# Conditioned residual layers: gathered weights, gated MLP with adapters, split float32

A Trainium2 kernel in raw Bass, and a series of changes to it. Each change is traced through the code, then its result is given.

The kernel pushes 16 sample pairs, in four groups of four, through a gathered per-sample layer, a gated MLP with per-sample low-rank adapters, a low-rank-adapted linear layer and a second gathered layer, with the first two residual sums kept in `X1`. Most float32 matmul operands are split into a high part written by ACT and a low part written by the vector engine, and PE sums three products in PSUM. The first block walks hidden tiles as steps t, sixteen per group, with `turn` for steps 0 and 1 of a later group and `inner` for the rest; layer 0 and the adapter input of the next group are interleaved there. Pool gathers rows and copies adapter columns in chunks of two steps through a ring of four slots. Counting semaphores order producers and consumers across the engines, and a second block runs the last two layers.

## The inputs

The reference program's inputs, by name, type and shape:

~~~text
x: float32 [32, 64, 512]
itok_B_0_7: int32 [32]
fside_8xS_0: float32 [8, 64]
itok_B_0_6: int32 [32]
itok_B_1_198: int32 [32]
L0_cond_weights: float32 [8, 64, 64]
L1_cond_Wg: float32 [512, 2048]
L1_cond_Wu: float32 [512, 2048]
L1_cond_Wd: float32 [2048, 512]
L1_cond_Ag: float32 [8, 512, 16]
L1_cond_Bg: float32 [8, 16, 2048]
L1_cond_Au: float32 [8, 512, 16]
L1_cond_Bu: float32 [8, 16, 2048]
L1_cond_Ad: float32 [8, 2048, 16]
L1_cond_Bd: float32 [8, 16, 512]
L2_cond_W: float32 [512, 512]
L2_cond_A: float32 [8, 16, 512]
L2_cond_Bm: float32 [8, 512, 16]
L2_cond_scalings: float32 [8]
L3_cond_weights: float32 [200, 64, 64]
~~~

## The kernel

This version passes the check below. Parts that the changes do not touch are left out, as marked.

~~~python
import concourse.bass as bass
from concourse import mybir
from contextlib import ExitStack
def conditioned_residual_stack(nc, x, idx_a, bias0, idx_b, idx_c, w0, wg, wu, wd, ag, bg, au, bu, ad, bd,
                               w2, a2, b2, scal2, w3, out):
    f32, r32, i32 = mybir.dt.float32, mybir.dt.float32r, mybir.dt.int32
    u32 = mybir.dt.uint32
    ALU = mybir.AluOpType
    ACT = mybir.ActivationFunctionType
    X = mybir.AxisListType.X
    SAMPLES, POS, FEAT = x.shape
    HIDDEN = wg.shape[1]
    ADAPTERS, _, RANK = ag.shape
    P = 128
    PAIRS = SAMPLES // 2
    GP = 4
    GROUPS = PAIRS // GP
    TOK = GP * P
    KT = FEAT // P
    FT = HIDDEN // P
    SLOTS = ADAPTERS * RANK
    T = GROUPS * FT
# ... lines 23 to 30 left out
    with ctx:
        def sb(name, shape, dt=f32, stack=ctx):
            return stack.enter_context(nc.sbuf_tensor(name, shape, dt))
        def sem(name):
            return ctx.enter_context(nc.semaphore(name))
        bank = [ctx.enter_context(nc.psum_tensor(f"bank{i}", [P, 512], f32)) for i in range(8)]
# ... lines 37 to 41 left out
        XT = sb("XT", [P, 2, KT, 2 * TOK], r32)
        DS, DQ = 4, GP // 2
        HALF = DS * RANK
        assert 2 * HALF == P
        AGU = sb("AGU", [P, 2, DQ, KT, P], r32)
# ... lines 47 to 49 left out
        UT = sb("UT", [P, 2, 2 * TOK], r32, early)
        ad_raw = sb("ad_raw", [P, FT, SLOTS], f32, early)
        BDS = sb("BDS", [P, DQ, 2, FEAT], r32, early)
        GU = 2 * KT * P
        DMAS = 3
        NB = 2 * KT + 2 * DQ
        BSTEPS, RING = 2, 4
        CHUNKS = T // BSTEPS
# ... lines 58 to 64 left out
        def later(n, least):
            return not isinstance(n, int) or n >= least
        def load_weights(eng, f, s):
            g2 = stage[s][:, 0:GU].rearrange("p (j k f) -> p j k f", j=2, k=KT)
            cols = ds(f * P, P)
            for j, w in enumerate((wg, wu)):
                eng.dma_start(g2[:, j, :, :], w.rearrange("(k p) f -> p k f", p=P)[:, :, cols]).then_inc(s_wload[s], 16)
            eng.dma_start(stage[s][:, GU:GU + FEAT], wd[cols, :]).then_inc(s_wload[s], 16)
        def parts(s, slot):
            return ((stage[s][:, 0:GU].rearrange("p (n f) -> p n f", f=P), slice(0, 2 * KT)),
                    (braw[:, ds(slot, 1), :, s * P:(s + 1) * P].rearrange("p a n f -> p (a n) f"), slice(2 * KT, NB)))
        def gu_high(act, t, s, n, slot):
            (w, wn), (b, bn) = parts(s, slot)
            act.wait_ge(s_wload[s], 16 * DMAS * (n + 1))
            if later(t, 2):
                act.wait_ge(s_up, t - 1)
            nc.scalar.activation(gu[s][:, 0, wn, :], w, ACT.Copy)
            act.wait_ge(s_bload, 16 * 2 * DQ * (n + 1))
            nc.scalar.activation(gu[s][:, 0, bn, :], b, ACT.Copy).then_inc(s_guh, 1)
        def gu_low(dve, t, s, slot):
            dve.wait_ge(s_guh, t + 1)
            for src, at in parts(s, slot):
                last = nc.vector.tensor_tensor(gu[s][:, 1, at, :], src, gu[s][:, 0, at, :].bitcast(f32), ALU.subtract)
            last.then_inc(s_gul, 1)
# ... lines 89 to 105 left out
        naptf = sb("naptf", [P, ADAPTERS], f32, early)
        beq = sb("beq", [P, PAIRS, ADAPTERS], f32, early)
        bias = sb("bias", [P, PAIRS], f32, early)
        raws = sb("raws", [P, KT * FEAT], f32, early)
        agu_raw = raws[:, 0:2 * KT * SLOTS].rearrange("p (j k n) -> p j k n", j=2, k=KT)
        w0raw = raws[:, 2 * KT * SLOTS:].rearrange("p (a d) -> p a d", d=POS)
        assert 2 * KT * SLOTS + PAIRS * POS == KT * FEAT and SLOTS * KT == FEAT
        w0bd = [sb(f"w0bd{s}", [P, 2, P], r32, early) for s in range(2)]
        x1s = [sb(f"x1s{s}", [P, FEAT], f32, early) for s in range(2)]
        hid = [sb(f"hid{s}", [P, TOK], f32, early) for s in range(2)]
        assert DQ == 2 and KT * P == FEAT == TOK
        s_idx = [sem(f"s_idx{n}") for n in range(3)]
        s_small, s_tab, s_tab2, s_dch, s_pch = (sem(n) for n in
            ("s_small", "s_tab", "s_tab2", "s_dch", "s_pch"))
        s_boffs, s_sel = sem("s_boffs"), sem("s_sel")
        s_adsel, s_asel, s_ah, s_al = sem("s_adsel"), sem("s_asel"), sem("s_ah"), sem("s_al")
        s_bdload, s_bdh, s_bdl, s_moves = sem("s_bdload"), sem("s_bdh"), sem("s_bdl"), sem("s_moves")
        s_consts, s_ident, s_offs = sem("s_consts"), sem("s_ident"), sem("s_offs")
        s_zero = sem("s_zero")
        s_xload = [sem(f"s_xload{p}") for p in range(GP)]
        s_xrest = sem("s_xrest")
        s_xkept = [sem(f"s_xkept{s}") for s in range(2)]
        s_w0first = [sem(f"s_w0first{p}") for p in range(GP)]
        s_w0 = [sem(f"s_w0_{s}") for s in range(2)]
        s_w3 = sem("s_w3")
        s_xh, s_w0h, s_xsplit, s_l0, s_x1 = sem("s_xh"), sem("s_w0h"), sem("s_xsplit"), sem("s_l0"), sem("s_x1")
        s_tr, s_xth, s_xtl, s_u, s_um, s_uh, s_ul = (sem(n) for n in
            ("s_tr", "s_xth", "s_xtl", "s_u", "s_um", "s_uh", "s_ul"))
        LORA = 1 + GP // 2
        DTOK = TOK // DQ
# ... lines 136 to 144 left out
        s_gate, s_silu, s_hid, s_hh, s_hl, s_down = (sem(n) for n in
            ("s_gate", "s_silu", "s_hid", "s_hh", "s_hl", "s_down"))
        s_tt, s_th, s_tl = sem("s_tt"), sem("s_th"), sem("s_tl")
        w2_raw = raws[:, :].rearrange("p (k f) -> p k f", k=KT)
        a2_raw = x1s[0]
        b2_raw = x1s[1][:, :].rearrange("p (k n) -> p k n", k=KT)
        W2T = XT[:, :, :, 0:FEAT]
        A2T = AGU[:, :, 0, :, :]
        B2T = AGU[:, :, 1, :, :].rearrange("p a k f -> p a (k f)")
        TABS = KT + 2
        tab = [(W2T[:, :, n, :], [w2_raw[:, k, n * P:(n + 1) * P] for k in range(KT)]) for n in range(KT)]
        tab.append((A2T.rearrange("p a k f -> p a (k f)"), [a2_raw[:, k * P:(k + 1) * P] for k in range(KT)]))
        tab.append((B2T, [b2_raw[:, k, :] for k in range(KT)]))
        tab_bank = [bank[7], bank[0], bank[7], bank[0], bank[1], bank[7]]
        assert TOK == FEAT
        s_udm, s_udh, s_udl, s_lb, s_x2 = (sem(n) for n in ("s_udm", "s_udh", "s_udl", "s_lb", "s_x2"))
        x2s = [xh[s].bitcast(f32) for s in range(2)]
        c_x2 = [sem(f"c_x2_{s}") for s in range(2)]
        with nc.Block() as block:
            @block.sync
            def _(sp):
                def load_idx(n, v):
                    sp.dma_start(idx[:, n, :], v.partition_broadcast(P)).then_inc(s_idx[n], 16)
                def load_x(p):
                    sp.dma_start(X1[:, p, :], x_pairs[p * P:(p + 1) * P, :]).then_inc(s_xload[p], 16)
                def keep(p, s):
                    sp.wait_ge(s_x1, p + 1)
                    sp.dma_start(X1[:, ds(p, 1), :], x1s[s][:, :]).then_inc(s_xkept[s], 16)
                def load(t, f, s):
                    sp.wait_ge(s_wdl, t - 1)
                    sp.wait_ge(s_gul, t - 1)
                    load_weights(sp, f, s)
                def inner(t0, p0=None):
                    if p0 is None:
                        with sp.Fori(1, FT // 2) as i:
# ... lines 180 to 222 left out
                for s in range(2):
                    sp.wait_ge(s_xkept[s], 16 * PAIRS // 2)
                sp.wait_ge(s_x2, 1)
                sp.wait_ge(s_bdl, GROUPS)
                for s in range(2):
                    sp.dma_start(x2s[s][:, :, :], X1[:, 2 * s:2 * s + 2, :]).then_inc(c_x2[s], 16)
            @block.gpsimd
            def _(pool):
                nc.gpsimd.iota(row_i[:, 0:1], [[0, 1]], base=0, channel_multiplier=1).then_inc(s_consts, 1)
                nc.gpsimd.iota(lane[:, :], [[0, PAIRS]], base=0, channel_multiplier=1).then_inc(s_consts, 1)
                nc.gpsimd.iota(napt[:, :], [[1, ADAPTERS]], base=0, channel_multiplier=0).then_inc(s_consts, 1)
                nc.gpsimd.memset(ident[:, :], 0.0).then_inc(s_pch, 1)
                pool.wait_ge(s_pch, 1)
                nc.gpsimd.affine_select(out=ident[:, :], in_=ident[:, :], compare_op=ALU.not_equal, fill=1.0, base=0,
# ... lines 237 to 239 left out
                rows3 = w3.rearrange("n c d -> (n c) d")
                def gather_w0(p):
                    s = p % 2
                    if p >= GP + 2:
                        pool.wait_ge(s_w0[s], 16 * (p // 2 - GP // 2))
                    nc.gpsimd.indirect_dma_start(
                        w0raw[:, p, :], None, rows0,
                        bass.IndirectOffsetOnAxis(offs[:, 0, p:p + 1].bitcast(u32), 0)).then_inc(
                            s_w0first[p] if p < GP else s_w0[s], 16)
                def gather_b(c):
                    if c >= RING:
                        pool.wait_ge(s_gul, BSTEPS * (c - RING + 1))
                    if c >= 1:
                        pool.wait_ge(s_bload, 16 * 2 * DQ * c)
                    g, f = c * BSTEPS // FT, c * BSTEPS % FT
                    for j, rows in enumerate((bg_rows, bu_rows)):
                        for q in range(DQ):
                            nc.gpsimd.indirect_dma_start(
                                braw[:, c % RING, DQ * j + q, :], None, rows,
                                bass.IndirectOffsetOnAxis(boffs[:, DQ * g + q:DQ * g + q + 1].bitcast(u32), 0),
                                element_offset=f * P).then_inc(s_bload, 16)
                def adapters(g):
                    return [nc.gpsimd.value_load(idx[0:1, 0, n:n + 1], min_val=0, max_val=ADAPTERS - 1) * RANK
                            for n in range(2 * GP * g, 2 * GP * (g + 1))]
                def select_ad(c, cols):
                    if c >= RING:
                        pool.wait_ge(s_wdl, BSTEPS * (c - RING + 1))
                    f = c * BSTEPS % FT
                    for n, col in enumerate(cols):
                        last = nc.gpsimd.tensor_copy(
                            adsel[:, c % RING, :, n // DS, n % DS * RANK:(n % DS + 1) * RANK],
                            ad_raw[:, f:f + BSTEPS, ds(col, RANK)])
                    last.then_inc(s_adsel, 1)
                def select_a(g, cols):
                    if g >= 1:
                        pool.wait_ge(s_tr, GP * (g + 1))
                        for s in range(2):
                            pool.wait_ge(s_xkept[s], 16 * GP * (g + 1) // 2)
                    for n, col in enumerate(cols):
                        raw = (x1s if g >= 1 else hid)[n // DS][:, :].rearrange("p (k m) -> p k m", k=KT)
                        for j in range(2):
                            at = j * HALF + n % DS * RANK
                            last = nc.gpsimd.tensor_copy(raw[:, :, at:at + RANK], agu_raw[:, j, :, ds(col, RANK)])
                    last.then_inc(s_asel, 1)
                def gather_bd(g):
                    pool.wait_ge(s_al, min(g + 2, GROUPS))
                    if g >= 1:
                        pool.wait_ge(s_bdl, g)
                    for q in range(DQ):
                        nc.gpsimd.indirect_dma_start(
                            x1s[q][:, :], None, bd_rows,
                            bass.IndirectOffsetOnAxis(boffs[:, DQ * g + q:DQ * g + q + 1].bitcast(u32), 0)).then_inc(s_bdload, 16)
                for p in range(GP):
                    gather_w0(p)
                pool.wait_ge(s_boffs, 1)
                gather_b(0)
                pool.wait_ge(s_idx[0], 16)
                cols = adapters(0)
                pool.wait_ge(s_tab, 16 * 2 * KT)
                select_a(0, cols)
                for p in range(GP, PAIRS):
                    gather_w0(p)
                pool.wait_ge(s_tab2, 16 * ADAPTERS)
                select_ad(0, cols)
                for c in range(1, RING):
                    gather_b(c)
                    select_ad(c, cols)
                pool.wait_ge(s_offs, 2)
                for p in range(PAIRS):
                    nc.gpsimd.indirect_dma_start(
                        w3raw[:, p, :], None, rows3,
                        bass.IndirectOffsetOnAxis(offs[:, 1, p:p + 1].bitcast(u32), 0)).then_inc(s_w3, 16)
                per_group = FT // BSTEPS
                for c in range(RING, CHUNKS):
                    g = c // per_group
                    if c % per_group == per_group - 1 and g + 1 < GROUPS:
                        next_cols = adapters(g + 1)
                        select_a(g + 1, next_cols)
                    if c % per_group == 0:
                        cols = next_cols
                    if c % per_group == 2 and g >= 1:
                        gather_bd(g - 1)
                    if c == CHUNKS - RING + 2:
                        gather_bd(g)
                    gather_b(c)
                    select_ad(c, cols)
                pool.wait_ge(s_bdload, 16 * DQ * GROUPS)
                pool.wait_ge(s_w3, 16 * PAIRS)
            @block.scalar
            def _(act):
                act.dma_start(scal[:, :], scal2.partition_broadcast(P)).then_inc(s_small, 16)
                with nc.allow_non_contiguous_dma(reason="512 values, once"):
                    for s in range(2):
                        act.dma_start(biasT[s * POS:(s + 1) * POS, :], bias0.rearrange("n d -> d n")).then_inc(s_small, 16)
                def x_high(p, s):
                    if not later(p, GP):
                        act.wait_ge(s_xload[p], 16)
                    if later(p, 2):
                        act.wait_ge(s_l0, p - 1)
                    nc.scalar.activation(xh[s][:, 0, :], X1[:, ds(p, 1), :].rearrange("p a t -> p (a t)"), ACT.Copy).then_inc(s_xh, 1)
                def w0_high(p, s, n):
                    if later(p, GP):
                        act.wait_ge(s_w0[s], 16 * (n + 1 - GP // 2))
                    else:
                        act.wait_ge(s_w0first[p], 16)
                    for h in range(2):
                        last = nc.scalar.activation(w0bd[s][h * POS:(h + 1) * POS, 0, h * POS:(h + 1) * POS],
                                                    w0raw[h * POS:(h + 1) * POS, ds(p, 1), :], ACT.Copy)
                    last.then_inc(s_w0h, 1)
                def xt_high(p, col, bank):
                    act.wait_ge(s_tr, p + 1)
                    nc.scalar.activation(XT[:, 0, :, ds(col, P)],
                                         bank[:, :].rearrange("p (k t) -> p k t", k=KT), ACT.Copy).then_inc(s_xth, 1)
                def a_high(g):
                    act.wait_ge(s_asel, g + 1)
                    if later(g, 1):
                        act.wait_ge(s_u, g)
                    for q in range(DQ):
                        last = nc.scalar.activation(AGU[:, 0, q, :, :].rearrange("p k m -> p (k m)"),
                                                    (x1s if later(g, 1) else hid)[q][:, :], ACT.Copy)
                    last.then_inc(s_ah, 1)
                def bd_high(g):
                    act.wait_ge(s_bdload, 16 * DQ * (g + 1))
                    if later(g, 1):
                        act.wait_ge(s_lb, g)
                    for q in range(DQ):
                        last = nc.scalar.activation(BDS[:, q, 0, :], x1s[q][:, :], ACT.Copy)
                    last.then_inc(s_bdh, 1)
                def u_high(g):
                    act.wait_ge(s_u, g + 1)
                    nc.scalar.activation(us[:, 0, :], psA[:, :], ACT.Copy).then_inc(s_uh, 1)
                def wd_high(t, s, n, slot):
                    act.wait_ge(s_adsel, n + 1)
# ... lines 373 to 377 left out
                def silu(t, s):
                    act.wait_ge(s_gate, t + 1)
                    if later(t, 2):
                        act.wait_ge(s_hl, t - 1)
                    nc.scalar.activation(hid[s][:, :], psG[:, :], ACT.Silu).then_inc(s_silu, 1)
                def hid_high(t, s):
                    act.wait_ge(s_hid, t + 1)
                    if later(t, 2):
                        act.wait_ge(s_down, t - 1)
                    nc.scalar.activation(hs[s][:, 0, :], hid[s][:, :], ACT.Copy).then_inc(s_hh, 1)
                def rest(t, s, n, before):
                    wd_high(t - 1, 1 - s, n + s - 1, before)
                    silu(t - 1, 1 - s)
                def step(t, s, n, slot, before):
                    gu_high(act, t, s, n, slot)
                    rest(t, s, n, before)
                def ud_high(g):
                    act.wait_ge(s_udm, g + 1)
                    if later(g, 1):
                        act.wait_ge(s_lb, g)
                    nc.scalar.activation(uds[:, 0, :], udc[:, :], ACT.Copy).then_inc(s_udh, 1)
                def inner(t0, n0, g=None, cn=None):
                    def plain(i, s, slot, before):
                        step(t0 + 2 * i + s, s, n0 + i, slot, before)
                        hid_high(t0 + 2 * i + s - 1, 1 - s)
                    if g is None:
# ... lines 404 to 407 left out
                        for s in range(2):
                            plain(RING, s, 0, 0 if s else RING - 1)
                        act.wait_ge(s_bdl, GROUPS)
                        act.dma_start(a2_raw[:, :], a2.rearrange("n r f -> (n r) f")).then_inc(s_tab, 16)
                        for k in range(KT):
# ... lines 413 to 416 left out
                                plain(i, s, i - RING, i - RING + s - 1)
                        return
                    with act.Fori(1, LORA) as i:
                        for s in range(2):
                            p = GP * g + 2 * i + s - 2
                            x_high(p, s)
                            w0_high(p, s, GP // 2 * g + i - 1)
                            plain(i, s, i, i + s - 1)
                            xt_high(p, cn + (2 * i + s - 2) * P, psA)
                    for j in range(2):
                        for s in range(2):
                            plain(LORA + j, s, (LORA + j) % RING, (LORA + j + s - 1) % RING)
                            if (j, s) == (0, 0):
                                a_high(g)
                            if (j, s) == (0, 1):
                                u_high(g)
                    with act.Fori(LORA + 2, 2 * RING) as i:
                        for s in range(2):
                            plain(i, s, i - RING, i - RING + s - 1)
                act.wait_ge(s_zero, 2)
                for p in range(2):
                    x_high(p, p)
                for p in range(2):
                    w0_high(p, p, 0)
                x_high(2, 0)
                w0_high(2, 0, 1)
# ... lines 443 to 453 left out
                silu(0, 0)
                hid_high(0, 0)
                act.wait_ge(s_xrest, 16 * (GROUPS - 1))
                inner(0, 0, 1, TOK)
                def turn(g):
                    t0, n0 = FT * g, FT // 2 * g
                    step(t0, 0, n0, 0, RING - 1)
                    hid_high(t0 - 1, 1)
                    gu_high(act, t0 + 1, 1, n0, 0)
                    bd_high(g - 1)
                    ud_high(g - 1)
                    rest(t0 + 1, 1, n0, 0)
                    hid_high(t0, 0)
                with act.Fori(1, GROUPS - 1) as g:
                    turn(g)
                    inner(FT * g, FT // 2 * g, g + 1, (g - 1) * TOK)
                act.wait_ge(s_xsplit, PAIRS)
                act.wait_ge(s_asel, GROUPS)
                act.dma_start(w2_raw, w2.rearrange("(k p) f -> p k f", p=P)).then_inc(s_tab, 16)
                turn(GROUPS - 1)
                inner(FT * (GROUPS - 1), FT // 2 * (GROUPS - 1))
                wd_high(T - 1, 1, T // 2 - 1, RING - 1)
                silu(T - 1, 1)
                hid_high(T - 1, 1)
                def table_high(n):
                    act.wait_ge(s_tt, n + 1)
                    nc.scalar.activation(tab[n][0][:, 0, :], tab_bank[n][:, :], ACT.Copy).then_inc(s_th, 1)
                for n in range(3):
                    table_high(n)
# ... lines 483 to 486 left out
            def _(dve):
# ... lines 488 to 496 left out
                def offsets(j, n):
# ... lines 498 to 503 left out
                    link(shifted)
                    nc.vector.tensor_tensor(offs[:, j, :], offs[:, j, :], lane[:, :], ALU.add).then_inc(s_offs, 1)
                def rows_of_ranks():
                    link(nc.vector.tensor_scalar(row_i[:, 1:2], row_i[:, 0:1], RANK.bit_length() - 1, None, ALU.logical_shift_right))
# ... lines 508 to 544 left out
                def x_low(p, s):
# ... lines 546 to 552 left out
                    last.then_inc(s_xsplit, 1)
                def x1(p, s, n, bank):
                    dve.wait_ge(s_l0, p + 1)
                    if later(p, 2):
                        dve.wait_ge(s_tr, p - 1)
                        dve.wait_ge(s_xkept[s], 16 * n)
                    nc.vector.scalar_tensor_tensor(out=x1s[s][:, :], in0=bank[:, :], scalar=bias[:, ds(p, 1)],
                                                   in1=X1[:, ds(p, 1), :].rearrange("p a t -> p (a t)"),
                                                   op0=ALU.add, op1=ALU.add).then_inc(s_x1, 1)
                def xt_low(p, col, bank):
                    dve.wait_ge(s_xth, p + 1)
                    nc.vector.tensor_tensor(XT[:, 1, :, ds(col, P)],
                                            bank[:, :].rearrange("p (k t) -> p k t", k=KT),
                                            XT[:, 0, :, ds(col, P)].bitcast(f32), ALU.subtract).then_inc(s_xtl, 1)
                def a_low(g):
                    dve.wait_ge(s_ah, g + 1)
                    for q in range(DQ):
                        last = nc.vector.tensor_tensor(AGU[:, 1, q, :, :].rearrange("p k m -> p (k m)"),
                                                       (x1s if later(g, 1) else hid)[q][:, :],
                                                       AGU[:, 0, q, :, :].rearrange("p k m -> p (k m)").bitcast(f32),
                                                       ALU.subtract)
                    last.then_inc(s_al, 1)
                def bd_low(g):
                    dve.wait_ge(s_bdh, g + 1)
                    for q in range(DQ):
                        last = nc.vector.tensor_tensor(BDS[:, q, 1, :], x1s[q][:, :], BDS[:, q, 0, :].bitcast(f32),
                                                       ALU.subtract)
                    last.then_inc(s_bdl, 1)
                def u_low(g):
                    dve.wait_ge(s_uh, g + 1)
                    nc.vector.tensor_tensor(us[:, 1, :], psA[:, :], us[:, 0, :].bitcast(f32),
                                            ALU.subtract).then_inc(s_ul, 1)
                def u_own(g, j, c, bank):
                    dve.wait_ge(s_sel, 2 * g + j + 1)
                    nc.vector.tensor_tensor(UT[:, j, ds(c, TOK)].rearrange("p (q n t) -> p q n t", q=DQ, n=DS),
                                            bank[:, :].rearrange("p (q n t) -> p q n t", q=DQ, n=DS),
                                            own[:, :].unsqueeze(1).unsqueeze(3).to_broadcast([P, DQ, DS, POS]),
                                            ALU.mult).then_inc(s_um, 1)
# ... lines 591 to 596 left out
                def gated(t, s):
                    dve.wait_ge(s_up, t + 1)
                    dve.wait_ge(s_silu, t + 1)
                    nc.vector.tensor_tensor(hid[s][:, :], psUp[:, :], hid[s][:, :], ALU.mult).then_inc(s_hid, 1)
                def hid_low(t, s):
                    dve.wait_ge(s_hh, t + 1)
# ... lines 603 to 613 left out
                def x2(g):
                    dve.wait_ge(s_lb, g + 1)
                    for j in range(GP):
                        dst = X1[:, ds(GP * g + j, 1), :].rearrange("p a f -> p (a f)")
                        last = nc.vector.tensor_tensor(dst, psD[j][:, :], dst, ALU.add)
                    last.then_inc(s_x2, 1)
                def rest(t, s, before):
                    wd_low(t - 1, 1 - s, before)
                    gated(t - 1, 1 - s)
                    hid_low(t - 1, 1 - s)
                def step(t, s, slot, before):
                    gu_low(dve, t, s, slot)
                    rest(t, s, before)
                def inner(t0, g=None, cn=None):
                    def plain(i, s, slot, before):
                        step(t0 + 2 * i + s, s, slot, before)
# ... lines 630 to 640 left out
                    with dve.Fori(1, LORA) as i:
                        for s in range(2):
                            p = GP * g + 2 * i + s - 2
                            x_low(p, s)
                            plain(i, s, i, i + s - 1)
                            x1(p, s, GP // 2 * g + i - 1, psA)
                            xt_low(p, cn + (2 * i + s - 2) * P, psA)
                    for j in range(2):
                        for s in range(2):
                            plain(LORA + j, s, (LORA + j) % RING, (LORA + j + s - 1) % RING)
                            if (j, s) == (0, 0):
                                a_low(g)
                            if (j, s) == (0, 1):
                                u_low(g)
                            if j == 1:
                                u_own(g, s, cn, psA)
                    with dve.Fori(LORA + 2, 2 * RING) as i:
                        for s in range(2):
                            plain(i, s, i - RING, i - RING + s - 1)
                def turn(g):
                    step(FT * g, 0, 0, RING - 1)
                    gu_low(dve, FT * g + 1, 1, 0)
                    bd_low(g - 1)
                    ud_mask(g - 1)
                    rest(FT * g + 1, 1, 0)
                    x2(g - 1)
                rows_of_ranks()
                offsets(0, 0)
                gather_rows()
                x_low(0, 0)
                x_low(1, 1)
                offsets(1, 2)
# ... lines 673 to 713 left out
            def _(pe):
                def layer0(p, s, bank):
                    pe.wait_ge(s_xsplit, p + 1)
                    if bank is psA:
# ... lines 718 to 722 left out
                    last.then_inc(s_l0, 1)
                def transposes(p, s, bank):
                    pe.wait_ge(s_x1, p + 1)
                    if bank is not psA and p >= 2:
                        pe.wait_ge(s_xtl, p - 1)
                    for k in range(KT):
                        last = nc.tensor.transpose(bank[:, k * P:(k + 1) * P], x1s[s][:, k * P:(k + 1) * P], ident[:, :])
                    last.then_inc(s_tr, 1)
                def lora_in(g, c):
                    pe.wait_ge(s_xtl, GP * g + GP)
                    pe.wait_ge(s_al, g + 1)
                    for q in range(DQ):
                        for k in range(KT):
                            for n, (a, b) in enumerate(((0, 0), (0, 1), (1, 0))):
                                last = nc.tensor.matmul(psA[:, q * DTOK:(q + 1) * DTOK], AGU[:, a, q, k, :],
                                                        XT[:, b, k, ds(c + q * DTOK, DTOK)],
                                                        start=(k == 0 and n == 0), stop=(k == KT - 1 and n == 2))
                    last.then_inc(s_u, 1)
                def select(g, j, bank):
                    pe.wait_ge(s_ul, g + 1)
                    if later(g, 1) and j == 1:
                        pe.wait_ge(s_um, 2 * g + 1)
                    for a in range(2):
                        at = 2 * j + 1 - a
                        last = nc.tensor.matmul(bank[:, :], moves[:, at:at + 2, :].rearrange("p a m -> p (a m)"),
                                                us[:, a, :], start=(a == 0), stop=(a == 1))
                    last.then_inc(s_sel, 1)
# ... lines 750 to 763 left out
                def gate(t, s, c):
                    pe.wait_ge(s_gul, t + 1)
                    if later(t, 1):
                        pe.wait_ge(s_silu, t)
                    half(0, s, c, psG, s_gate)
                def up(t, s, c):
                    if later(t, 1):
                        pe.wait_ge(s_hid, t)
                    half(1, s, c, psUp, s_up)
# ... lines 773 to 796 left out
                def inner(t0, c, g=None, cn=None):
                    def plain(i):
                        for s in range(2):
                            t = t0 + 2 * i + s
                            gate(t, s, c)
                            up(t, s, c)
                            down(t - 1, 1 - s)
                    if g is not None:
                        with pe.Fori(1, 1 + GP // 2) as i:
                            for s in range(2):
                                t, p = t0 + 2 * i + s, GP * g + 2 * i + s - 2
                                layer0(p, s, psA)
                                gate(t, s, c)
                                transposes(p, s, psA)
                                up(t, s, c)
                                down(t - 1, 1 - s)
                        for j in range(2):
                            for s in range(2):
                                t = t0 + 2 * (LORA + j) + s
                                if (j, s) == (0, 1):
                                    lora_in(g, cn)
                                if j == 1:
                                    select(g, s, psA)
                                gate(t, s, c)
                                up(t, s, c)
                                down(t - 1, 1 - s)
                    with pe.Fori(1 if g is None else LORA + 2, FT // 2) as i:
                        plain(i)
                def turn(g, c):
                    t0 = FT * g
                    pe.wait_ge(s_um, 2 * g + 2)
                    gate(t0, 0, c)
                    down(t0 - 1, 1, final=True)
                    up(t0, 0, c)
                    gate(t0 + 1, 1, c)
                    lora_down(g - 1)
                    up(t0 + 1, 1, c)
                    pe.wait_ge(s_x2, g)
                    down(t0, 0, first=True)
                layer0(0, 0, psL0[0])
# ... lines 837 to 872 left out
                for n in range(3, TABS):
                    table(n)
                lora_down(GROUPS - 1)
        early.close()
        DUO = 2 * P
        DUOS = PAIRS // 2
        x2t = [sb(f"x2t{s}", [P, 2, KT, DUO], r32) for s in range(2)]
        u2 = sb("u2", [P, DUO])
        u2s = sb("u2s", [P, 2, DUO], r32)
        x3 = [[sb(f"x3_{s}_{q}", [P, FEAT]) for q in range(2)] for s in range(2)]
        x3s = [sb(f"x3s{q}", [P, 2, FEAT], r32) for q in range(2)]
        w3bd = [sb(f"w3bd{q}", [P, 2, P], r32) for q in range(2)]
        y = [sb(f"y{q}", [P, FEAT]) for q in range(2)]
        pT, pU, pL2, pL3 = bank[0:2], bank[2], bank[3:5], bank[5:7]
        c_zero = sem("c_zero")
        c_out = [sem(f"c_out{q}") for q in range(2)]
        c_tr, c_xh, c_xl, c_u, c_um, c_uh, c_ul, c_l2, c_x3, c_x3h, c_x3l, c_w3h, c_w3l, c_l3, c_y = (sem(n) for n in
            ("c_tr", "c_xh", "c_xl", "c_u", "c_um", "c_uh", "c_ul", "c_l2", "c_x3", "c_x3h", "c_x3l", "c_w3h", "c_w3l",
             "c_l3", "c_y"))
        with nc.Block() as block:
            @block.sync
            def _(sp):
                def reload(d, s):
                    sp.wait_ge(c_tr, 2 * d + 2)
                    sp.dma_start(x2s[s][:, :, :], X1[:, ds(2 * d + 4, 2), :]).then_inc(c_x2[s], 16)
                def store(d):
                    for q in range(2):
                        sp.wait_ge(c_y, 2 * d + q + 1)
                        sp.dma_start(out_pairs[ds((2 * d + q) * P, P), :], y[q][:, :]).then_inc(c_out[q], 16)
                reload(0, 0)
                reload(1, 1)
# ... lines 904 to 912 left out
            def _(act):
                def xt_high(d, s):
                    for q in range(2):
                        act.wait_ge(c_tr, 2 * d + q + 1)
                        if later(d, 2) and q == 0:
                            act.wait_ge(c_l2, 2 * d - 2)
                        nc.scalar.activation(x2t[s][:, 0, :, q * P:(q + 1) * P],
                                             pT[q][:, :].rearrange("p (k t) -> p k t", k=KT), ACT.Copy).then_inc(c_xh, 1)
                def u_high(d):
                    act.wait_ge(c_um, d + 1)
                    if later(d, 1):
                        act.wait_ge(c_l2, 2 * d)
                    nc.scalar.activation(u2s[:, 0, :], u2[:, :], ACT.Copy).then_inc(c_uh, 1)
# ... lines 926 to 939 left out
                def duos(i):
                    for s in range(2):
                        d = 2 * i + s
                        x3_high(d - 2, s)
                        xt_high(d, s)
                        u_high(d - 1)
# ... lines 946 to 952 left out
            def _(dve):
                for q in range(2):
                    nc.vector.memset(w3bd[q][:, :, :].bitcast(f32), 0.0).then_inc(c_zero, 1)
                def xt_low(d, s):
                    for q in range(2):
                        dve.wait_ge(c_xh, 2 * d + q + 1)
                        nc.vector.tensor_tensor(x2t[s][:, 1, :, q * P:(q + 1) * P],
                                                pT[q][:, :].rearrange("p (k t) -> p k t", k=KT),
                                                x2t[s][:, 0, :, q * P:(q + 1) * P].bitcast(f32), ALU.subtract).then_inc(c_xl, 1)
# ... lines 962 to 982 left out
                def x3_sum(d, s, q):
                    dve.wait_ge(c_l2, 2 * d + q + 1)
                    nc.vector.tensor_tensor(x3[s][q][:, :], pL2[q][:, :],
                                            X1[:, ds(2 * d + q, 1), :].rearrange("p a t -> p (a t)"), ALU.add).then_inc(c_x3, 1)
                def y_sum(d, s, q):
                    dve.wait_ge(c_l3, 2 * d + q + 1)
                    if later(d, 1):
                        dve.wait_ge(c_out[q], 16 * d)
                    nc.vector.tensor_tensor(y[q][:, :], pL3[q][:, :], x3[s][q][:, :], ALU.add).then_inc(c_y, 1)
                xt_low(0, 0)
                xt_low(1, 1)
                u_mask(0)
                x3_sum(0, 0, 0)
                x3_sum(0, 0, 1)
                def duos(i):
                    for s in range(2):
                        d = 2 * i + s
                        x3_low(d - 2, s)
                        xt_low(d, s)
                        u_mask(d - 1)
                        for q in range(2):
                            y_sum(d - 2, s, q)
                            x3_sum(d - 1, 1 - s, q)
# ... lines 1006 to 1017 left out
            def _(pe):
                def transposes(d, s, n):
                    pe.wait_ge(c_x2[s], 16 * (n + 1))
                    for q in range(2):
                        if later(d, 1):
                            pe.wait_ge(c_xl, 2 * d + q - 1)
                        for k in range(KT):
                            last = nc.tensor.transpose(pT[q][:, k * P:(k + 1) * P], x2s[s][:, q, k * P:(k + 1) * P], ident[:, :])
                        last.then_inc(c_tr, 1)
                def lora_in(d, s):
                    pe.wait_ge(c_xl, 2 * d + 2)
                    if later(d, 1):
                        pe.wait_ge(c_um, d)
                    for k in range(KT):
                        for n, (a, b) in enumerate(((0, 0), (0, 1), (1, 0))):
                            last = nc.tensor.matmul(pU[:, 0:DUO], A2T[:, a, k, :], x2t[s][:, b, k, :],
                                                    start=(k == 0 and n == 0), stop=(k == KT - 1 and n == 2))
                    last.then_inc(c_u, 1)
                def layer2(d, s, q):
                    if later(d, 1):
                        pe.wait_ge(c_x3, 2 * d + q - 1)
                    for k in range(KT):
                        for n, (a, b) in enumerate(((0, 0), (0, 1), (1, 0))):
                            nc.tensor.matmul(pL2[q][:, :], x2t[s][:, a, k, q * P:(q + 1) * P], W2T[:, b, k, :],
                                             start=(k == 0 and n == 0), stop=False)
                def lora_out(d, q):
                    pe.wait_ge(c_ul, d + 1)
                    for n, (a, b) in enumerate(((0, 0), (0, 1), (1, 0))):
                        last = nc.tensor.matmul(pL2[q][:, :], u2s[:, a, q * P:(q + 1) * P], B2T[:, b, :], start=False, stop=(n == 2))
                    last.then_inc(c_l2, 1)
                def layer3(d, q):
                    pe.wait_ge(c_x3l, 2 * d + q + 1)
                    pe.wait_ge(c_w3l, 2 * d + q + 1)
                    if later(d, 1):
                        pe.wait_ge(c_y, 2 * d + q - 1)
                    for n, (a, b) in enumerate(((0, 0), (0, 1), (1, 0))):
                        last = nc.tensor.matmul(pL3[q][:, :], w3bd[q][:, a, :], x3s[q][:, b, :], start=(n == 0), stop=(n == 2))
                    last.then_inc(c_l3, 1)
                transposes(0, 0, 0)
                transposes(1, 1, 0)
                lora_in(0, 0)
                for q in range(2):
                    layer2(0, 0, q)
                for q in range(2):
                    lora_out(0, q)
                def duos(i):
                    for s in range(2):
                        d = 2 * i + s
                        transposes(d, s, i)
                        lora_in(d - 1, 1 - s)
                        for q in range(2):
                            layer2(d - 1, 1 - s, q)
                        for q in range(2):
                            layer3(d - 2, q)
                            lora_out(d - 1, q)
# ... lines 1073 to 1083 left out
_INS = ['x', 'itok_B_0_7', 'fside_8xS_0', 'itok_B_0_6', 'itok_B_1_198', 'L0_cond_weights', 'L1_cond_Wg', 'L1_cond_Wu',
        'L1_cond_Wd', 'L1_cond_Ag', 'L1_cond_Bg', 'L1_cond_Au', 'L1_cond_Bu', 'L1_cond_Ad', 'L1_cond_Bd', 'L2_cond_W',
        'L2_cond_A', 'L2_cond_Bm', 'L2_cond_scalings', 'L3_cond_weights']
_OUTS = [((32, 64, 512), 'float32')]
def kernel(**inputs):
# ... lines 1089 to 1094 left out
    for name in _INS:
        a = _np.ascontiguousarray(inputs[name])
        arrays[f"in_{name}_dram"] = a
        args.append(nc.dram_tensor(f"in_{name}_dram", a.shape, _mybir.dt.from_np(a.dtype), kind="ExternalInput").ap())
    for i, (shape, dtype) in enumerate(_OUTS):
        dt = _mybir.dt.from_np(_np.dtype(dtype))
        args.append(nc.dram_tensor(f"out_{i}_dram", shape, dt, kind="ExternalOutput").ap())
# ... lines 1102 to 1105 left out
~~~

## The check

Each version is built for the chip and then run in the instruction-level simulator with its race detector on. The run must end, and the outputs must be finite and agree with the reference within bounds. A version can fail by a data race (a PSUM bank conflict among them), a semaphore race, a deadlock, NaN or inf, wrong values, a read of memory that it has not written, or a refusal by the build. The simulator fills memory that was never written with NaN and refuses most reads of bytes that still belong to an earlier tile.

## Change 1, to the kernel above

~~~diff
--- before.py
+++ after.py
@@ -883,7 +883,7 @@
         x3s = [sb(f"x3s{q}", [P, 2, FEAT], r32) for q in range(2)]
         w3bd = [sb(f"w3bd{q}", [P, 2, P], r32) for q in range(2)]
         y = [sb(f"y{q}", [P, FEAT]) for q in range(2)]
-        pT, pU, pL2, pL3 = bank[0:2], bank[2], bank[3:5], bank[5:7]
+        pT, pU, pL2, pL3 = bank[0:2], bank[6], (bank[7], bank[5]), bank[2:4]
         c_zero = sem("c_zero")
         c_out = [sem(f"c_out{q}") for q in range(2)]
         c_tr, c_xh, c_xl, c_u, c_um, c_uh, c_ul, c_l2, c_x3, c_x3h, c_x3l, c_w3h, c_w3l, c_l3, c_y = (sem(n) for n in
@@ -991,6 +991,10 @@
                     nc.vector.tensor_tensor(y[q][:, :], pL3[q][:, :], x3[s][q][:, :], ALU.add).then_inc(c_y, 1)
                 xt_low(0, 0)
                 xt_low(1, 1)
+                for j in range(GP):
+                    dst = X1[:, PAIRS - GP + j, :]
+                    last = nc.vector.tensor_tensor(dst, psD[j][:, :], dst, ALU.add)
+                last.then_inc(s_x2, 1)
                 u_mask(0)
                 x3_sum(0, 0, 0)
                 x3_sum(0, 0, 1)
@@ -1056,8 +1060,9 @@
                 transposes(0, 0, 0)
                 transposes(1, 1, 0)
                 lora_in(0, 0)
-                for q in range(2):
-                    layer2(0, 0, q)
+                layer2(0, 0, 0)
+                pe.wait_ge(s_x2, GROUPS)
+                layer2(0, 0, 1)
                 for q in range(2):
                     lora_out(0, q)
                 def duos(i):
~~~

The change reassigns the second block's PSUM banks, adds the last group's `psD` to `X1` on the vector engine there, and makes `layer2(0, 0, 1)` wait on `s_x2`. Two things are to be checked: whether each last-group row of `X1` receives `psD` exactly once across both blocks, and whether no matmul into `pU`, `pL2` or `pL3` overwrites a `psD` bank before its add.

`x2(g)` adds `psD[j]` to `X1` rows 4g to 4g+3 and posts `s_x2` once; `turn` runs it for groups 0 to 2. In the kernel above the second block writes `bank[2]` to `bank[4]` at its start, through `lora_in(0, 0)` and `layer2(0, 0, q)`, with no wait on `s_x2`. Group 3 is therefore drained in its first block, which leaves `s_x2` at 4. The diff deletes no line there, so rows 12 to 15 receive `psD` twice and the new increment is the fifth.

`layer2(0, 0, 1)` writes `pL2[1]`, now `bank[5]`, the `psD` bank that the new `pe.wait_ge(s_x2, GROUPS)` stands before. `GROUPS` is 4, so the wait is met on entry. Otherwise PE knows of the vector engine's work in this block only `c_xl` at 2, posted by `xt_low(0, 0)`, ahead of `xt_low(1, 1)` and the four adds. PE can write `bank[5]` while the vector engine reads it. The PSUM page of the Trainium skill makes that a collision; it comes before the doubled rows reach an output.

Verdict: it fails with a data race.

Result: the version failed with a data race.

~~~text
PsumBankConflict: PSUM bank conflict (core 0): PE WRITE(bank5) and the earlier DVE READ(bank5) both use PSUM bank 5, partitions 0-31, and nothing orders them: the earlier instruction is DVE instruction #565 and engine PE is only synchronized with DVE instructions through #559. Two engines may not access one 2048-byte PSUM bank within the same 32-partition quadrant at the same time, reads included and whether or not their bytes overlap (here partitions 0-127 on DVE and 0-127 on PE): the bank is one single-ported RAM per partition and the hardware does not arbitrate. On trn2 the NEFF runs to completion and NRT reports TRAINIUM_NC_ERROR_TYPE_PSUM_COLLISION (NRT_EXEC_COMPLETED_WITH_ERR, code 1004), a colliding read can return corrupted data and a colliding Activation or DVE write is mostly dropped; measured for every pairing of a PE write, an Activation read or write and a DVE read or write in one block, clean across quadrants and across banks. Order the two with a semaphore wait, or put them on different banks. (neuron-cc's scheduler fences such pairs, in a pass concourse does not run; Tile serializes the accesses to each PSUM bank.)
[cut]
~~~

## Change 2, to the kernel above

~~~diff
--- before.py
+++ after.py
@@ -276,10 +276,9 @@
                         for s in range(2):
                             pool.wait_ge(s_xkept[s], 16 * GP * (g + 1) // 2)
                     for n, col in enumerate(cols):
-                        raw = (x1s if g >= 1 else hid)[n // DS][:, :].rearrange("p (k m) -> p k m", k=KT)
-                        for j in range(2):
-                            at = j * HALF + n % DS * RANK
-                            last = nc.gpsimd.tensor_copy(raw[:, :, at:at + RANK], agu_raw[:, j, :, ds(col, RANK)])
+                        raw = (x1s if g >= 1 else hid)[n // DS][:, :].rearrange("p (k j m) -> p j k m", k=KT, j=2)
+                        at = n % DS * RANK
+                        last = nc.gpsimd.tensor_copy(raw[:, :, :, at:at + RANK], agu_raw[:, :, :, ds(col, RANK)])
                     last.then_inc(s_asel, 1)
                 def gather_bd(g):
                     pool.wait_ge(s_al, min(g + 2, GROUPS))
@@ -312,8 +311,9 @@
                 per_group = FT // BSTEPS
                 for c in range(RING, CHUNKS):
                     g = c // per_group
+                    if c % per_group == per_group - 2 and g + 1 < GROUPS:
+                        next_cols = adapters(g + 1)
                     if c % per_group == per_group - 1 and g + 1 < GROUPS:
-                        next_cols = adapters(g + 1)
                         select_a(g + 1, next_cols)
                     if c % per_group == 0:
                         cols = next_cols
@@ -323,6 +323,12 @@
                         gather_bd(g)
                     gather_b(c)
                     select_ad(c, cols)
+                    if g >= 1 and c - per_group < PAIRS:
+                        p = c - per_group
+                        nc.gpsimd.indirect_dma_start(
+                            w3raw[:, p, :], None, rows3,
+                            bass.IndirectOffsetOnAxis(offs[:, 1, p:p + 1].bitcast(u32), 0)).then_inc(s_w3, 16)
+                assert CHUNKS - per_group >= PAIRS
                 pool.wait_ge(s_bdload, 16 * DQ * GROUPS)
                 pool.wait_ge(s_w3, 16 * PAIRS)
             @block.scalar
~~~

The change merges the copies in `select_a`, reads `next_cols` one chunk earlier, and adds `w3raw` gathers to the chunk loop, leaving the earlier code between those hunks as it stands. Two things are to be checked: whether all writes to each `w3raw[:, p, :]` are ordered and covered by the final `s_w3` wait, and whether the `p j k m` view addresses the same elements as before.

The first sixteen `w3raw` gathers add 256 to `s_w3`, and the loop issues sixteen more at c = 8 to 23, so the final wait for 256 is met by the first set alone. `gather_b(c)` also waits for `s_bload` at 64c. `gather_b(4)` follows the first set and `gather_b(5)` waits for it, at 320. By the DMA page of the Trainium skill, all 16 engines post for a GpSimd DMA, and each post lands only after that engine's earlier writes. The first set has landed before c = 8.

The last repeat, p = 15, precedes `gather_b(24)`, and `gather_b(25)` waits for 1600, so the second set has landed before Pool finishes. Both sets use the same `offs` and `rows3`, so the bytes agree.

The old copy wrote element k·128 + j·64 + 16·(n % 4) + r. `(k j m)` over 512 with k = 4 and j = 2 leaves m = 64 and reaches the same elements, and `agu_raw` is walked j, k, r too. `cols` still changes only at `c % per_group == 0`.

Verdict: it passes the check.

Result: the version passed the check.

## Change 3, to the kernel above

~~~diff
--- before.py
+++ after.py
@@ -423,13 +423,13 @@
                             w0_high(p, s, GP // 2 * g + i - 1)
                             plain(i, s, i, i + s - 1)
                             xt_high(p, cn + (2 * i + s - 2) * P, psA)
+                    a_high(g)
                     for j in range(2):
                         for s in range(2):
                             plain(LORA + j, s, (LORA + j) % RING, (LORA + j + s - 1) % RING)
-                            if (j, s) == (0, 0):
-                                a_high(g)
-                            if (j, s) == (0, 1):
+                            if j == 0 and s == 0:
                                 u_high(g)
+                    bd_high(g - 1)
                     with act.Fori(LORA + 2, 2 * RING) as i:
                         for s in range(2):
                             plain(i, s, i - RING, i - RING + s - 1)
@@ -460,7 +460,6 @@
                     step(t0, 0, n0, 0, RING - 1)
                     hid_high(t0 - 1, 1)
                     gu_high(act, t0 + 1, 1, n0, 0)
-                    bd_high(g - 1)
                     ud_high(g - 1)
                     rest(t0 + 1, 1, n0, 0)
                     hid_high(t0, 0)
~~~

The change moves ACT's `a_high(g)` ahead of the `j` loop, `u_high(g)` one step earlier, and `bd_high(g - 1)` from `turn` into `inner`. Two things are to be checked: whether Pool can raise `s_asel` to `g + 1` without the ACT steps now behind `a_high(g)`, and whether `gather_bd(g - 1)` can complete `s_bdload` without the ACT steps now behind `bd_high(g - 1)`.

`a_high(1)` waits for `s_asel` at 2, posted by `select_a(1, ...)`, which Pool calls at c = 7 because `per_group` is 8. Ahead of that call stands `select_ad(6, cols)`, waiting for `s_wdl` at 2·(6 − 4 + 1) = 6. The sixth count comes from `wd_low` for t = 5, in the vector engine's step 6, behind `gu_low` for t = 6, which waits for `s_guh` at 7. ACT posts the seventh in `gu_high` for t = 6, inside `plain(LORA, ...)`, now behind `a_high(1)`.

With steps up to 5 done, `s_asel` is 1, `s_wdl` 5 and `s_guh` 6. ACT waits for Pool, Pool for the vector engine, and the vector engine for ACT.

`gather_bd(0)` is issued at c = 10. Before it `select_ad(8, cols)` needs `s_wdl` at 10, from `wd_low` for t = 9 in step 10, behind `gu_low(10)`. That needs `s_guh` at 11, from a `gu_high` that now stands behind `bd_high(0)`. This second circle is not reached, because `a_high(1)` already stops ACT before step 6.

Verdict: it deadlocks.

Result: the version deadlocked.

~~~text
DeadlockException: Deadlock detected!
simulate(): machine quiescent with 9 timeline(s) still parked — deadlock:
  Core 0: DVE waits for ACT, ACT waits for PL, PL waits for DVE.
  The program has branches, so an instruction said to be still to come may never run.
  Core 0: DVE is stuck at I-4669 (TensorTensor, kernel.py:87): s_guh (Sem103) is 6 and must be >= 7. ACT I-3535 (Activation, kernel.py:83) would add 1, but comes 5 instructions after I-3528, where ACT is stuck; 23 more instructions would add to it.
  Core 0: ACT is stuck at I-3528 (EventSemaphore, just before kernel.py:358): s_asel (Sem117) is 1 and must be >= 2. PL I-1316 (TensorCopy, kernel.py:282) would add 1, but comes 72 instructions after I-8446, where PL is stuck; 2 more instructions would add to it.
[cut]
~~~
